# A change to a kernel

A Trainium2 kernel in raw Bass. Each change is traced through the code before it is run; then its result is given, and at the end why.

## The inputs

From the reference program:

~~~python
kernel_name = 'mk_decoder_preln_d1_seqx_r4_095a4c'
~~~

The reference program's inputs, by name, type and shape:

~~~text
x: float32 [4, 1024, 256]
ctx_1024: float32 [4, 77, 256]
L0_attn_qkv_w: float32 [768, 256]
L0_attn_qkv_b: float32 [768]
L0_attn_out_w: float32 [256, 256]
L0_attn_out_b: float32 [256]
L0_xattn_Wq: float32 [256, 256]
L0_xattn_bq: float32 [256]
L0_xattn_Wk: float32 [256, 256]
L0_xattn_bk: float32 [256]
L0_xattn_Wv: float32 [256, 256]
L0_xattn_bv: float32 [256]
L0_xattn_Wo: float32 [256, 256]
L0_xattn_bo: float32 [256]
L0_ffn_W_router: float32 [256, 8]
L0_ffn_b_router: float32 [8]
L0_ffn_W1: float32 [8, 256, 1024]
L0_ffn_b1: float32 [8, 1024]
L0_ffn_W2: float32 [8, 1024, 256]
L0_ffn_b2: float32 [8, 256]
~~~

## The kernel

This version passes the check below. Parts that the changes do not touch are left out, as marked.

~~~python
from collections import Counter
from contextlib import ExitStack
import numpy as np
import concourse.bass as bass
from concourse import mybir
F32 = mybir.dt.float32
F32R = mybir.dt.float32r
F16 = mybir.dt.float16
BF16 = mybir.dt.bfloat16
I32 = mybir.dt.int32
ALU = mybir.AluOpType
ACT = mybir.ActivationFunctionType
AX = mybir.AxisListType
P = 128
NB, S, D = 4, 1024, 256
NH, DH = 16, 16
CTX = 77
NE, FF = 8, 1024
TOPK = 2
EPS = 1e-5
NT = S // P
DC = D // P
FC = FF // P
BANK = 512
NCH = S // BANK
HG = 4
NG = NH // HG
LAST = NB * NG - 1
TOK = NB * S
NTT = TOK // P
NBLK = (TOK * TOPK) // P + NE - 1
REGION = TOK + P
NIDLE = NE - 1
NROW = NE * REGION + NIDLE * P
VW = DH + 1
CT = 32
TOKEN, CODE, SECOND, MORE = range(D, D + 4)
SENT = D + 4
NSUB = S // (2 * P)
NPART = 3
PAIRS = [(0, 0), (0, 1), (0, 2), (1, 0), (1, 1), (2, 0)]
SPECIAL = len(PAIRS) * DH
MAX_ROW = SPECIAL + 4 * NSUB
ROWS = MAX_ROW + NPART
TWO_ONES = float(np.array(0x3F803F80, np.uint32).view(np.float32))
NSET = 3
NSCORE, NMAX, NBACK = 3, 2, 2
AV_BANK = NSCORE + NMAX + NBACK
NPROB = 8
UNITS = HG * NCH * NT
LEAD = 14
PACE_DONE = (4.0, 3.6, 3.6, 4.4)
PACE_NEXT = (2.4, 2.4, 2.4, 0.0)
MOST = 12
NX, NY, NW = 4, 2, 3
EARLY = ((NB - 1) * S * TOPK - NE * (P - 1)) // P
TABLES = ((0, EARLY), (EARLY, NBLK))
TABLE_PARTS = 6
WHOLE, FORE, AFT = (0, NT), (0, NT // 2), (NT // 2, NT)
EMPTIED = {"max": "maxed", "max_turn": "nrow", "turn": "turned", "proj": "rest", "vproj": "values",
# ... lines 61 to 63 left out
PARTS = {"proj": (DC, 10), "vproj": (2, 11), "out": (2, 11), "cross": (2, 18), "cross_out": (2, 16), "logits": (2, 12)}
class Plan:
    def __init__(self):
        self.steps = []
        self.rings = {"max": [], "back": []}
        self.place = {}
        self.free = {}
        self.number = {}
        self.counts = Counter()
        self.after = {}
        self.open = False
    def add(self, *step):
        self.counts[step[0]] += 1
        self.number[step] = self.counts[step[0]]
        self.steps.append(step)
        self.fills(step)
    def fills(self, step):
        if step[0] in EMPTIED and step not in self.place:
            ring = self.ring(step)
            self.place[step] = len(ring)
            ring.append(step)
    def ring(self, step):
        return self.rings["max" if step[0] == "max" else "back"]
    def parts(self, step):
        return PARTS.get(step[0], (1, 0))[0]
    def add_part(self, i, *step):
        self.open = i < self.parts(step) - 1
        if not self.open:
            self.add(*step)
        else:
            self.fills(step)
            self.steps.append(("part", i, *step))
    def upto(self, *step):
        return self.number[step]
    def bank(self, *step):
        if step[0] == "max":
            return NSCORE + self.place[step] % NMAX
        return NSCORE + NMAX + self.place[step] % NBACK
    def emptier(self, *step):
        ring = self.ring(step)
        at = self.place[step] - (NMAX if step[0] == "max" else NBACK)
        return (EMPTIED[ring[at][0]], *ring[at][1:]) if at >= 0 else None
def pause(steps):
    for _ in range(steps):
        yield 0
def plan():
    p = Plan()
    add = p.add
    users = {"done": [None, None], "next": [None, None]}
    def in_parts(*step):
        for i in range(p.parts(step)):
            p.add_part(i, *step)
            if i < p.parts(step) - 1:
                yield PARTS[step[0]][1]
# ... lines 118 to 122 left out
        add("aggr", which, b, tiles)
        add("rstd", which, b, tiles)
# ... lines 125 to 130 left out
    def turn(which, b, tiles):
        mine = users["next" if which == "pre" else "done"]
        for c in range(DC):
            for four in range(tiles[0] // 4, tiles[1] // 4):
                if c == 0 and mine[four]:
                    p.free["turned", which, b, c, four] = mine[four]
                add("turn", which, b, c, four)
                add("turned", which, b, c, four)
                yield 6
        yield 0
# ... lines 141 to 148 left out
        for mo in range(DC):
# ... lines 150 to 161 left out
        for two in range(NT // 2):
# ... lines 163 to 166 left out
    def stage_out(b, mo):
        yield from pause(5)
        add("stage", b, mo)
        yield from pause(4)
        split.add((b, mo))
        spread_when_ready()
# ... lines 173 to 179 left out
        for which in range(2):
# ... lines 181 to 184 left out
        for mo in range(DC):
# ... lines 186 to 205 left out
        yield from turn("on", b, tiles)
        for two in twos:
# ... lines 208 to 211 left out
        yield from layer_norm("mid", b, tiles)
# ... lines 213 to 215 left out
        yield from turn("mid", b, tiles)
# ... lines 217 to 225 left out
        for two in twos:
# ... lines 227 to 261 left out
        add("rows", b, tiles)
# ... lines 263 to 275 left out
    def table(which):
        for i in range(TABLE_PARTS):
            add("table", which, i)
            yield 0
    def turn_block(n):
        add("xi_turn", n)
        add("xi_turned", n)
    def up_half(n, half):
        add("up", n, half)
        add(("hid_fore", "hid_aft")[half], n)
# ... lines 286 to 305 left out
    def done_batches():
        yield from context_products()
        for b in range(1, NB):
            while now["ended"] < NG * b:
                yield 0
            yield from complete(b - 1, WHOLE)
        while ("on", LAST, 0) not in p.number:
            yield 0
        yield from complete(NB - 1, FORE)
    def next_batches():
        for b in range(1, NB):
            while now["ended"] < NG * (b - 1):
                yield 0
            yield from prepare(b)
    def spread_when_ready():
        while now["spread"] < NB * NG:
            G = now["spread"]
            if (G >= NSET and now["ended"] <= G - NSET) or (G // NG, G % NG * HG // 8) not in split:
                return
            add("spread", G)
            now["spread"] += 1
    def row_maxima(G):
        for hh in range(HG):
            for qt in range(NT):
                for kc in range(NCH):
                    add("max", G, hh, qt, kc)
                    add("maxed", G, hh, qt, kc)
                    now["maxima"] += 1
                    yield
        add("nmax", G)
        placing.append(row_place(G))
    def row_place(G):
        yield from pause(3)
        add("max_turn", G)
        yield
        add("nrow", G)
        add("max_rows", G)
    def all_maxima():
        for G in range(1, NB * NG):
            while now["spread"] <= G:
                yield
            yield from row_maxima(G)
    def finish(G, ch):
        add("av", G, ch)
        yield from pause(2)
        add("av_turn", G, ch)
        yield
        add("on", G, ch)
    def step_on(parts):
        if parts and not p.open and next(parts[0], "end") == "end":
            parts.pop(0)
    now = {"unit": 0, "ended": 0, "spread": 0, "maxima": 0}
    placing, closing, staging = [], [], []
    split = set()
    done = done_batches()
    coming = next_batches()
    opening = prepare(0)
    for _ in range(NT // 2 + 3):
        next(opening)
    add("fill")
    add("specials")
    next(done)
    while not split:
        next(opening)
    add("late_in")
    for i, _ in enumerate(row_maxima(0)):
        next(done if i % 2 else opening, None)
    for _ in opening:
# ... lines 374 to 394 left out
    for G in range(NB * NG):
        def unit(ch, kt, hh):
            add("score", G, ch, kt, hh)
            add("exp", G, ch, kt, hh)
            now["unit"] += 1
            late = now["unit"] + UNITS + LEAD - now["maxima"]
            for _ in range(min(late, 2)):
                next(maxima, None)
            step_on(placing)
            step_on(staging)
# ... lines 405 to 441 left out
    for _ in table(1):
        next(work)
    assert ("load", EARLY) not in p.number
    for _ in work:
        pass
    return p
PREFETCH = {LAST - 3: [("w2", n) for n in range(4)], LAST - 2: [("w2", n) for n in range(4, 8)],
            LAST - 1: [("b1", None), ("b2", None)]}
NWEIGHTS = sum(len(parts) for parts in PREFETCH.values())
def build(nc, t):
    p = plan()
    with ExitStack() as ctx:
        names = ["x0_in0", "x0_in1", "x0_in2", "x0_in3", "x_in", "x_next", "proj_in", "special_in", "special_out", "late_in",
                 "context_in", "max_rows", "stored", "scattered", "idle_zeroed", "weights_in", "added",
                 "first_set", "filled", "chain", "specials_rounded", "q_specials", "k_ones", "staged0", "staged1", "slopes_done", "zeroed", "route_in"]
        names += [f"spread{i}" for i in range(NSET)]
        names += [f"slots_in{i}" for i in range(NX)]
        names += [f"w1_in{i}" for i in range(NW)]
        names = sorted({*names, *p.counts})
        sem = {n: ctx.enter_context(nc.semaphore(n)) for n in names}
        ps = ctx.enter_context(nc.psum_tensor("ps", [P, 8, BANK], F32))
        dram = lambda name, shape: nc.dram_tensor(name, shape, F32, kind="Internal").ap()
        rows_in = dram("expert_rows", [NROW, SENT])
        kspec_dram = nc.dram_tensor("key_special_rows", [NH * DH, S], BF16, kind="Internal").ap()
        qspec_dram = nc.dram_tensor("query_special_rows", [DH, S], BF16, kind="Internal").ap()
        stage = nc.dram_tensor("parts_of_rows", [2, 2, NPART, D, S], BF16, kind="Internal").ap()
        sb = lambda name, shape, dt=F32: ctx.enter_context(nc.sbuf_tensor(name, shape, dt))
# ... lines 469 to 475 left out
        with ExitStack() as stack:
            sb = lambda name, shape, dt=F32: stack.enter_context(nc.sbuf_tensor(name, shape, dt))
            split = [[sb(f"{a}_part{n}", [P, DC, S], BF16) for a in "qk"] for n in range(NPART)]
# ... lines 479 to 487 left out
                qa[i], ka[i] = (sb(f"stacked_{a}{i}", [P, HG, S], BF16) for a in "qk")
# ... lines 489 to 493 left out
            on = sb("on", [P, NT, D])
# ... lines 495 to 505 left out
            ctx_keys = sb("ctx_keys", [P, NB, DC, CTX])
            ctx_vals = sb("ctx_vals", [CTX, NB, D])
            ctx_bias = sb("ctx_bias", [1, NB, CTX])
# ... lines 509 to 515 left out
            earlier, every = sb("earlier", [P, P]), sb("every", [P, P])
# ... lines 517 to 520 left out
            upto = sb("upto", [P, NT + 1, NE])
# ... lines 522 to 525 left out
        with ExitStack() as stack:
            sb = lambda name, shape, dt=F32: stack.enter_context(nc.sbuf_tensor(name, shape, dt))
# ... lines 528 to 556 left out
        NC = NB * CTX
        cw = [xn[:, 2 * i:2 * i + 2, 0:D] for i in range(3)]
        cx = xr[:, 0:NB, :]
        cT, kT, vT = (flat(xT[:, :, :])[:, n * DC * NC:(n + 1) * DC * NC].rearrange("p (c n) -> p c n", c=DC) for n in range(3))
        cbias = [sc[:, 1, 2 * i:2 * i + 2] for i in range(3)]
        pT_of = lambda b, four: av[0:CTX, :] if (b, four) == (NB - 1, NCH - 1) else pT[:, :]
        spread_in = lambda G: 16 * (2 * len(PAIRS) + 1) * (G // NSET + 1)
        staged_in = lambda b: 16 * 2 * NPART * (b + 1)
        attend_of = lambda G, ch, kt: (G * NCH + ch) * NT + kt + 1
        unit_of = lambda G, ch, kt, hh: ((G * NCH + ch) * NT + kt) * HG + hh
        n_scatters = lambda b: 16 * TOPK * NT * (b + 1)
        last_of = lambda tiles: tiles[1] - 1
        av_before = lambda G, ch: p.upto("av", *((G, 0) if ch else (G - 1, NCH - 1)))
        block = ctx.enter_context(nc.Block())
        @block.sync
        def _(e):
            for i in range(NT // 2):
                e.dma_start(xr_next[:, 2 * i:2 * i + 2, :], x_rows(0)[:, 2 * i:2 * i + 2, :]).then_inc(sem[f"x0_in{i}"], 16)
            e.dma_start(ident[:, :], t["c_ident"]).then_inc(sem["proj_in"], 16)
            e.dma_start(wqkv[:, :, :], t["wqkv"].rearrange("(c p) n -> p c n", p=P)).then_inc(sem["proj_in"], 16)
            e.dma_start(bqk[:, :, :], t["bqk"]).then_inc(sem["proj_in"], 16)
            e.dma_start(bv_all[:, :], t["bv"].broadcast_to([P, D])).then_inc(sem["proj_in"], 16)
            for kind, *k in p.steps:
                if kind == "specials":
# ... lines 581 to 583 left out
                    e.dma_start(slope_in, t["c_slopes"].broadcast_to([P, NH])).then_inc(sem["special_in"], 16)
                    e.wait_ge(sem["specials_rounded"], 2)
                    e.dma_start(kspec_dram.rearrange("(a p) n -> p a n", p=P), kround).then_inc(sem["special_out"], 16)
                    e.dma_start(qspec_dram, qround).then_inc(sem["special_out"], 16)
                    e.wait_ge(sem["special_out"], 32)
                    e.wait_ge(sem["k_ones"], 1)
                    for i in range(NSET):
                        for hh in range(HG):
                            e.dma_start(qa[i][SPECIAL:MAX_ROW, hh, :], qspec_dram).then_inc(sem["q_specials"], 16)
                elif kind == "late_in":
                    e.dma_start(wo[:, :, :], t["wo"].rearrange("(c p) n -> p c n", p=P)).then_inc(sem["late_in"], 16)
                    e.dma_start(bo_all[:, :], t["bo"].broadcast_to([P, D])).then_inc(sem["late_in"], 16)
# ... lines 596 to 600 left out
                elif kind == "route_setup":
                    e.wait_ge(sem["zeroed"], 1)
                    for n in range(NIDLE):
                        e.dma_start(rows_in[NE * REGION + n * P:NE * REGION + (n + 1) * P, :], no_rows[:, :]).then_inc(sem["idle_zeroed"], 16)
                    e.dma_start(t["out"][TOK:TOK + P, :], no_rows[:, 0:D]).then_inc(sem["idle_zeroed"], 16)
                elif kind == "spread":
                    G, = k
                    b, g, i = G // NG, G % NG, G % NSET
                    mo = g * HG // 8
                    e.wait_ge(sem[f"staged{mo}"], staged_in(b))
                    if G >= NSET:
                        e.wait_ge(sem["attend"], attend_of(G - NSET, NCH - 1, NT - 1))
                    if G == 0:
                        e.wait_ge(sem["k_ones"], 1)
                        e.wait_ge(sem["special_out"], 32)
                        e.wait_ge(sem["slopes_done"], 1)
                    heads = slice(g * HG * DH, (g + 1) * HG * DH)
                    by_row = lambda rows: rows.rearrange("(h d) n -> d h n", d=DH)
                    for j, (of_q, of_k) in enumerate(PAIRS):
                        rows = slice(DH * j, DH * (j + 1))
                        e.dma_start(qa[i][rows, :, :], by_row(stage[b % 2, 0, of_q, heads, :])).then_inc(sem[f"spread{i}"], 16)
                        e.dma_start(ka[i][rows, :, :], by_row(stage[b % 2, 1, of_k, heads, :])).then_inc(sem[f"spread{i}"], 16)
                    e.dma_start(ka[i][SPECIAL:MAX_ROW, :, :], by_row(kspec_dram[heads, :])).then_inc(sem[f"spread{i}"], 16)
                elif kind == "stage":
                    b, mo = k
                    e.wait_ge(sem["high"], p.upto("high", b, mo, 1, NCH - 1))
                    e.wait_ge(sem["mid"], p.upto("mid", b, mo, 1, NCH - 1))
                    e.wait_ge(sem["low"], p.upto("low", b, mo, 1, NCH - 1))
                    if b >= 2 and mo == 0:
                        for G in range(NG * (b - 2), NG * (b - 1)):
                            e.wait_ge(sem[f"spread{G % NSET}"], spread_in(G))
                    for n in range(NPART):
                        for a in range(2):
                            e.dma_start(stage[b % 2, a, n, mo * P:(mo + 1) * P, :], split[n][a][:, mo, :]).then_inc(sem[f"staged{mo}"], 16)
                elif kind == "max_rows":
                    G, = k
                    e.wait_ge(sem["nrow"], G + 1)
                    for n in range(NPART):
                        e.dma_start(qa[G % NSET][MAX_ROW + n:MAX_ROW + n + 1, :, :], nparts[:, n, :]).then_inc(sem["max_rows"], 16)
                elif kind == "store":
                    b, tiles = k
                    e.wait_ge(sem["add2"], p.upto("add2", b, last_of(tiles) // 2))
                    e.dma_start(out_rows(b)[:, part_of(tiles), :], xr[:, part_of(tiles), :]).then_inc(sem["stored"], 16)
                elif kind == "prefetch" and k[0] in PREFETCH:
                    G, = k
                    for made in range(LAST - NG + 1, LAST + 1):
                        e.wait_ge(sem[f"spread{made % NSET}"], spread_in(made))
                    e.wait_ge(sem["attend"], attend_of(G, NCH - 1, NT - 1))
                    e.wait_ge(sem["vproj"], p.upto("vproj", NB - 1, NT // 2 - 1))
                    for name, n in PREFETCH[G]:
# ... lines 651 to 681 left out
        def _(e):
            def side_bank(*step, first=True):
                before = p.emptier(*step)
                if before and first:
                    e.wait_ge(sem[before[0]], p.upto(*before))
                return p.bank(*step)
            for kind, *k in p.steps:
# ... lines 689 to 711 left out
                elif kind == "attend":
                    G, ch, kt = k
                    b, g = G // NG, G % NG
                    if kt == 0 and (G, ch) != (0, 0):
                        e.wait_ge(sem["av"], av_before(G, ch))
                    e.wait_ge(sem["exp"], unit_of(G, ch, kt, HG - 1) + 1)
                    for hh in range(HG):
                        c0 = (g * HG + hh) * VW
# ... lines 720 to 729 left out
                elif kind == "max":
                    G, hh, qt, kc = k
                    g, i = G % NG, G % NSET
                    if (hh, qt, kc) == (0, 0, 0):
                        e.wait_ge(sem[f"spread{i}"], spread_in(G))
                    if G == 0 and (hh, qt, kc) == (0, 0, 0):
                        e.wait_ge(sem["slopes_done"], 1)
                        e.wait_ge(sem["q_specials"], 16 * NSET * HG)
                    bank = side_bank(kind, *k)
                    m = e.matmul(ps[:, bank, :], qa[i][0:MAX_ROW, hh, qt * P:(qt + 1) * P],
                                 ka[i][0:MAX_ROW, hh, kc * BANK:(kc + 1) * BANK], start=True, stop=True)
# ... lines 741 to 744 left out
                elif kind == "max_turn":
                    G, = k
                    e.wait_ge(sem["nmax"], G + 1)
                    bank = side_bank(kind, *k)
                    e.transpose(ps[0:HG * NT, bank, 0:P], nmax[:, :], ident[:, :]).then_inc(sem["max_turn"], 1)
                elif kind == "turn":
                    which, b, c, four = k
# ... lines 752 to 754 left out
                        e.wait_ge(sem["on"], p.upto("on", NG * b + NG - 1, four))
# ... lines 756 to 847 left out
                        e.wait_ge(sem["context_in"], 8 * 16)
# ... lines 849 to 851 left out
                    m.then_inc(sem["c_turn"], 1)
# ... lines 853 to 855 left out
                        e.wait_ge(sem["c_turned"], DC)
# ... lines 857 to 859 left out
                    m.then_inc(sem["kv"], 1)
# ... lines 861 to 863 left out
                        e.wait_ge(sem["kv_made"], 2 * DC)
# ... lines 865 to 867 left out
                    m.then_inc(sem["qk"], 1)
# ... lines 869 to 872 left out
                    m.then_inc(sem["cb"], 1)
# ... lines 874 to 878 left out
                    m.then_inc(sem["cv"], 1)
# ... lines 880 to 921 left out
        def _(e):
            for kind, *k in p.steps:
# ... lines 924 to 935 left out
                elif kind == "norm":
                    which, b, tt = k
                    tiles = WHOLE if which == "pre" or b < NB - 1 else (FORE, AFT)[tt // 4]
                    if tt == tiles[0]:
# ... lines 940 to 942 left out
                        elif which == "mid":
                            e.wait_ge(sem["cv"], NB)
                    i = lane(which)
                    e.activation(normed_of(which)[:, tt, 0:D], rows_of(which)[:, tt, :], ACT.Identity, bias=shift2[i][:, tt:tt + 1],
                                 scale=rstd2[i][:, tt:tt + 1]).then_inc(sem["norm"], 1)
                elif kind == "turned":
# ... lines 949 to 952 left out
                    e.wait_ge(sem["turn"], p.upto("turn", *k))
                    e.activation(turned_of(which)[:, c, four * BANK:(four + 1) * BANK], ps[:, p.bank("turn", *k), :], ACT.Copy).then_inc(sem["turned"], 1)
                elif kind == "high":
                    b, mo, a, ch = k
                    if (mo, a, ch) == (0, 0, 0) and b == 0:
                        e.wait_ge(sem["scale_q"], 1)
                    if (a, ch) == (0, 0) and b:
                        e.wait_ge(sem[f"staged{mo}"], staged_in(b - 1))
                    e.wait_ge(sem["proj"], p.upto("proj", *k))
                    e.activation(split[0][a][:, mo, ch * BANK:(ch + 1) * BANK], ps[:, p.bank("proj", *k), :], ACT.Identity,
                                 bias=bqk[:, a, mo:mo + 1]).then_inc(sem["high"], 1)
                elif kind == "cross_exp":
                    b, tiles = k
                    e.wait_ge(sem["cross_max"], p.upto("cross_max", b, last_of(tiles) // 4))
                    e.activation(sc[:, part_of(tiles), :], sc[:, part_of(tiles), :], ACT.Exp, scale=D ** -0.5).then_inc(sem["cross_exp"], 1)
                elif kind == "p_turned":
                    b, four = k
                    if (b, four) == (NB - 1, NCH - 1):
                        e.wait_ge(sem["av_turn"], NB * NG * NCH)
                    elif p.upto("p_turned", *k) > 1:
                        e.wait_ge(sem["cross_out"], 2 * p.upto("p_turned", *k) - 2)
                    e.wait_ge(sem["p_turn"], p.upto("p_turn", *k))
                    e.activation(pT_of(b, four), ps[0:CTX, p.bank("p_turn", *k), :], ACT.Copy).then_inc(sem["p_turned"], 1)
                elif kind == "weigh_exp":
                    b, tiles = k
                    e.wait_ge(sem["weigh"], p.upto("weigh", b, tiles))
                    e.activation(wt[:, part_of(tiles)], wt[:, part_of(tiles)], ACT.Exp).then_inc(sem["weigh_exp"], 1)
                elif kind == "xi_turned":
                    n, = k
                    e.wait_ge(sem["xi_turn"], n + 1)
                    if n >= 2:
                        e.wait_ge(sem["up"], p.upto("up", n - 2, 1))
                    e.activation(xiT[n % 2][:, :, :].rearrange("p c n -> p (c n)"), ps[:, 0, 0:D], ACT.Copy).then_inc(sem["xi_turned"], 1)
                elif kind == "hid_fore":
                    n, = k
                    if n == 0:
                        e.wait_ge(sem["weights_in"], 16 * NWEIGHTS)
                        e.wait_ge(sem["attend"], attend_of(LAST, NCH - 1, NT - 1))
                    if n in (0, EARLY):
                        e.wait_ge(sem["table"], p.upto("table", n // EARLY, TABLE_PARTS - 1))
# ... lines 993 to 999 left out
        def split_rest(e, kind, b, mo, a, ch):
            n, cols = p.upto("rest", b, mo, a, ch), slice(ch * BANK, (ch + 1) * BANK)
            if kind == "mid":
                if (a, ch) == (0, 0) and b:
                    e.wait_ge(sem[f"staged{mo}"], staged_in(b - 1))
                e.wait_ge(sem["rest"], n)
                e.tensor_copy(split[1][a][:, mo, cols], rest_of[n % 2][:, :]).then_inc(sem["mid"], 1)
            else:
                e.wait_ge(sem["mid"], n)
                e.tensor_tensor(split[2][a][:, mo, cols], rest_of[n % 2][:, :], split[1][a][:, mo, cols], ALU.subtract).then_inc(sem["low"], 1)
        @block.vector
        def _(e):
            links = [0]
            def then(ins):
                links[0] += 1
                ins.then_inc(sem["chain"], 1)
                e.wait_ge(sem["chain"], links[0])
            for i in range(NSET):
                m = e.memset(ka[i][SPECIAL:P, :, :].bitcast(F32), TWO_ONES)
            m.then_inc(sem["k_ones"], 1)
            e.memset(minus_half[:, :], -0.5)
            e.memset(ones_row[:, :], 1.0).then_inc(sem["first_set"], 1)
            for kind, *k in p.steps:
                if kind == "maxed":
                    G, hh, qt, kc = k
                    e.wait_ge(sem["max"], p.upto("max", *k))
                    e.tensor_reduce(rmax[:, G % 2, hh * NT + qt, kc:kc + 1], ps[:, p.bank("max", *k), :], AX.X, ALU.max).then_inc(sem["maxed"], 1)
                elif kind == "nmax":
                    G, = k
                    e.wait_ge(sem["maxed"], HG * NT * NCH * (G + 1))
                    e.tensor_reduce(nmax[:, :], rmax[:, G % 2, :, :], AX.X, ALU.max).then_inc(sem["nmax"], 1)
                elif kind == "nrow":
                    G, = k
                    e.wait_ge(sem["max_turn"], G + 1)
                    if G:
                        e.wait_ge(sem["max_rows"], 16 * NPART * G)
                    then(e.tensor_scalar(nrow[:, :], ps[0:HG * NT, p.bank("max_turn", G), 0:P], -1.0, None, ALU.mult))
                    then(e.tensor_copy(nparts[:, 0, :], nrow[:, :]))
# ... lines 1038 to 1047 left out
                        e.wait_ge(sem["on"], p.upto("on", G, ch) - 1)
# ... lines 1049 to 1053 left out
                        rden[:, :].rearrange("p (t h) -> p t h", h=HG).unsqueeze(3).broadcast_to([P, 4, HG, DH]), ALU.mult).then_inc(sem["on"], 1)
# ... lines 1055 to 1073 left out
                    e.tensor_scalar(varp2[i][:, part_of(tiles)], mv2[i][:, part_of(tiles), 1], EPS, None, ALU.add).then_inc(sem["aggr"], 1)
# ... lines 1075 to 1077 left out
                    e.wait_ge(sem["rstd"], p.upto("rstd", *k))
# ... lines 1079 to 1083 left out
                    e.tensor_copy(kround, kraw).then_inc(sem["specials_rounded"], 1)
                    e.tensor_copy(qround, qraw).then_inc(sem["specials_rounded"], 1)
# ... lines 1086 to 1093 left out
                    e.wait_ge(sem["high"], p.upto("high", *k))
                    if n > 2:
                        e.wait_ge(sem["low"], n - 2)
# ... lines 1097 to 1105 left out
                            e.wait_ge(sem["filled"], 1)
# ... lines 1107 to 1114 left out
                elif kind in ("add1", "add2"):
# ... lines 1116 to 1120 left out
                    rows = flat(xr[:, 2 * two:2 * two + 2, :])
                    e.tensor_tensor(rows, ps[:, p.bank(made, *k), :], rows, ALU.add).then_inc(sem[kind], 1)
                elif kind == "cross_max":
                    b, four = k
                    e.wait_ge(sem["cross"], p.upto("cross", *k))
                    if b and four == 0:
                        e.wait_ge(sem["p_turn"], p.upto("p_turn", b - 1, NCH - 1))
                    fours = slice(4 * four, 4 * four + 4)
                    scv = ps[:, p.bank("cross", *k), 0:4 * CTX].rearrange("p (t j) -> p t j", t=4)
                    then(e.tensor_reduce(smax[:, fours], scv, AX.X, ALU.max))
                    e.tensor_tensor(sc[:, fours, :], scv, smax[:, fours].unsqueeze(2).broadcast_to([P, 4, CTX]), ALU.subtract).then_inc(sem["cross_max"], 1)
                elif kind == "cross_norm":
                    b, tiles = k
# ... lines 1134 to 1136 left out
                    then(e.reciprocal(smax[:, part], ssum[:, part]))
                    e.tensor_tensor(sc[:, part, :], sc[:, part, :], smax[:, part].unsqueeze(2).broadcast_to([P, tiles[1] - tiles[0], CTX]),
                                    ALU.mult).then_inc(sem["cross_norm"], 1)
                elif kind == "c_turned":
                    c, = k
                    e.wait_ge(sem["c_turn"], c + 1)
                    e.tensor_copy(cT[:, c, :], ps[:, p.bank("c_turn", c), 0:NC]).then_inc(sem["c_turned"], 1)
                elif kind == "kv_made":
                    which, mo = k
                    e.wait_ge(sem["kv"], p.upto("kv", *k))
                    e.wait_ge(sem["context_in"], 8 * 16)
                    e.tensor_scalar((kT, vT)[which][:, mo, :], ps[:, p.bank("kv", *k), 0:NC], cbias[which][:, mo:mo + 1], None,
                                    ALU.add).then_inc(sem["kv_made"], 1)
                elif kind == "qk_made":
                    mo, = k
                    e.wait_ge(sem["qk"], mo + 1)
                    e.tensor_copy(ctx_keys[:, :, mo, :], ps[:, p.bank("qk", mo), 0:NC].rearrange("p (b j) -> p b j", b=NB)).then_inc(sem["qk_made"], 1)
                elif kind == "cb_made":
                    e.wait_ge(sem["cb"], 1)
                    e.tensor_copy(ctx_bias[:, :, :].rearrange("p b j -> p (b j)"), ps[0:1, p.bank("cb"), 0:NC]).then_inc(sem["cb_made"], 1)
                elif kind == "cv_made":
                    b, = k
                    e.wait_ge(sem["cv"], b + 1)
                    e.tensor_copy(ctx_vals[:, b, :], ps[0:CTX, p.bank("cv", b), 0:D]).then_inc(sem["cv_made"], 1)
                elif kind == "route_setup":
                    e.wait_ge(sem["late_in"], 7 * 16)
                    e.memset(every[:, :], 1.0)
                    e.memset(count[:, :], 0.0)
                    e.memset(no_rows[:, 0:D], 0.0)
                    e.memset(no_rows[:, CODE:SENT], 0.0)
                    e.tensor_scalar(no_rows[:, TOKEN:TOKEN + 1].bitcast(I32), steps[:, P - 1:P], float(TOK), None, ALU.add).then_inc(sem["zeroed"], 1)
                    e.tensor_scalar(pick_order[:, :], steps[:, 0:NE], -1.0 / P, float(NE), ALU.mult, ALU.add)
                    then(e.tensor_scalar(region[:, :], steps[:, 0:NE], float(REGION // P), None, ALU.mult))
# ... lines 1170 to 1176 left out
                    def pick(which, src):
                        then(e.tensor_reduce(top[which][:, part], src[:, part, :], AX.X, ALU.max))
                        then(e.tensor_tensor(tmp[:, part, :], src[:, part, :], bc(top[which][:, part]), ALU.is_equal))
                        then(e.tensor_tensor(tmp[:, part, :], tmp[:, part, :], be(pick_order[:, :]), ALU.mult))
                        then(e.tensor_reduce(first[:, part], tmp[:, part, :], AX.X, ALU.max))
                        then(e.tensor_tensor(chosen[which][:, part, :], bc(first[:, part]), be(pick_order[:, :]), ALU.is_equal))
# ... lines 1183 to 1221 left out
                        e.tensor_tensor(xn[:, part, MORE], top[0][:, part], top[1][:, part], ALU.subtract).then_inc(sem["rows"], 1)
# ... lines 1223 to 1225 left out
                elif kind == "table":
                    which, i = k
                    n0, n1 = TABLES[which]
                    N = n1 - n0
# ... lines 1230 to 1298 left out
                                           op0=ALU.mult, op1=ALU.add).then_inc(sem["yo"], 1)
        @block.gpsimd
        def _(e):
            for kind, *k in p.steps:
                if kind == "rstd":
                    which, b, tiles = k
                    part = part_of(tiles)
                    if which == "pre" and b == 0:
                        e.wait_ge(sem["first_set"], 1)
                    e.wait_ge(sem["aggr"], p.upto("aggr", *k))
                    i = lane(which)
                    e.tensor_tensor(rstd2[i][:, part], varp2[i][:, part], minus_half[:, part], ALU.pow).then_inc(sem["rstd"], 1)
                elif kind in ("mid", "low") and k[0:2] != [0, 0]:
                    split_rest(e, kind, *k)
                elif kind == "fill":
                    e.memset(vt[0][:, :, :], 1.0)
                    e.memset(vt[1][:, :, :], 1.0).then_inc(sem["filled"], 1)
                elif kind == "specials":
                    e.wait_ge(sem["special_in"], 64)
                    e.wait_ge(sem["proj_in"], 64)
                    e.tensor_copy(ramps[:, :, :], ramp_in)
                    for h in range(NH):
                        m = e.tensor_scalar(slopes[:, h, :], ident[:, :], slope_in[:, h:h + 1], None, ALU.mult)
                    m.then_inc(sem["slopes_done"], 1)
                elif kind == "fetch_next":
                    b, = k
                    e.wait_ge(sem["norm"], p.upto("norm", "pre", b - 1, NT - 1))
                    e.dma_start(xr_next[:, :, :], x_rows(b)).then_inc(sem["x_next"], 16)
                elif kind == "fetch":
                    b, = k
                    if b == 0:
                        e.wait_ge(sem["cv"], NB)
                    else:
                        e.wait_ge(sem["norm"], p.upto("norm", "post", b - 1, NT - 1))
                        e.wait_ge(sem["stored"], 16 * b)
                    e.dma_start(xr[:, :, :], x_rows(b)).then_inc(sem["x_in"], 16)
                elif kind == "context_in":
                    for i, (w, b) in enumerate((("xwk", "xbk"), ("xwv", "xbv"), ("xwq", "xbq"))):
                        e.dma_start(cw[i], t[w].rearrange("(c p) n -> p c n", p=P)).then_inc(sem["context_in"], 16)
                        e.dma_start(cbias[i], t[b]).then_inc(sem["context_in"], 16)
                    e.dma_start(cx[0:CTX, :, :], t["ctx"].rearrange("b c d -> c b d")).then_inc(sem["context_in"], 16)
                    e.dma_start(xwo[:, :, :], t["xwo"].rearrange("(c p) n -> p c n", p=P)).then_inc(sem["context_in"], 16)
                elif kind == "bias1":
                    b, tt = k
# ... lines 1343 to 1346 left out
                elif kind == "bias2":
                    b, tt = k
                    if tt % 4 == 0:
                        e.wait_ge(sem["norm"], p.upto("norm", "mid", b, NT - 1 if b < NB - 1 else tt + 3))
                    e.tensor_tensor(xr[:, tt, :], xr[:, tt, :], xbo_all[:, :], ALU.add).then_inc(sem["bias2"], 1)
                elif kind == "scatter":
                    b, tt, which = k
                    tiles = WHOLE if b < NB - 1 else (FORE, AFT)[tt // 4]
                    if (tt, which) == (tiles[0], 0):
                        e.wait_ge(sem["rows"], p.upto("rows", b, tiles))
                    if (kind, *k) in p.after:
                        e.wait_ge(sem["exp"], p.after[kind, *k])
                    e.indirect_dma_start(rows_in, bass.IndirectOffsetOnAxis(ap=slot[which][:, b * NT + tt:b * NT + tt + 1], axis=0),
                                         xn[:, tt, :], None).then_inc(sem["scattered"], 16)
                elif kind == "added":
                    n, = k
# ... lines 1363 to 1373 left out
def constants():
# ... lines 1375 to 1389 left out
    first = np.tile(np.arange(P, dtype=np.float32)[None, :] * P, (P, 1))
# ... lines 1391 to 1400 left out
def kernel(**inputs):
# ... lines 1402 to 1421 left out
    t = {k: nc.dram_tensor("in_" + k, v.shape, mybir.dt.from_np(v.dtype), kind="ExternalInput").ap()
         for k, v in arrays.items()}
    t["out"] = nc.dram_tensor("out", [TOK + P, D], F32, kind="ExternalOutput").ap()
# ... lines 1425 to 1428 left out
~~~

## The check

Each version is built for the chip and then run in the instruction-level simulator with its race detector on. The run must end, and the outputs must be finite and agree with the reference within bounds. A version can fail by a data race, a semaphore race, a deadlock, NaN or inf, wrong values, a read of memory that it has not written, or a refusal by the build. The simulator fills memory that was never written with NaN and refuses most reads of bytes that still belong to an earlier tile. The race detector takes semaphore waits and drains, with what follows from them, as order. Queue order serves between TensorE's matmuls and transposes, except in the row-tile case below; on another engine it does not order a compute instruction's write after an earlier compute instruction's read, whatever the distance. It also counts as data races, when nothing orders them, two engines on one PSUM bank and 32-partition quadrant, reads included; two matmuls from different row tiles of one tiling mode into one bank and quadrant; and two Pool instructions in which different Q7 cores both read or both write the same 16 partitions, the cores being counted from each operand's start partition. A wait on an engine's compute instruction covers its earlier compute instructions. Most reads of SBUF or PSUM bytes last written under another tensor's name are refused, padding included.

## Change 1, to the kernel above

~~~diff
--- before.py
+++ after.py
@@ -364,9 +364,9 @@
         next(opening)
     add("fill")
     add("specials")
-    next(done)
     while not split:
         next(opening)
+    next(done)
     add("late_in")
     for i, _ in enumerate(row_maxima(0)):
         next(done if i % 2 else opening, None)
@@ -453,7 +453,7 @@
     with ExitStack() as ctx:
         names = ["x0_in0", "x0_in1", "x0_in2", "x0_in3", "x_in", "x_next", "proj_in", "special_in", "special_out", "late_in",
                  "context_in", "max_rows", "stored", "scattered", "idle_zeroed", "weights_in", "added",
-                 "first_set", "filled", "chain", "specials_rounded", "q_specials", "k_ones", "staged0", "staged1", "slopes_done", "zeroed", "route_in"]
+                 "first_set", "filled", "chain", "specials_rounded", "q_specials", "k_ones", "staged0", "staged1", "first_q", "first_k", "slopes_done", "zeroed", "route_in"]
         names += [f"spread{i}" for i in range(NSET)]
         names += [f"slots_in{i}" for i in range(NX)]
         names += [f"w1_in{i}" for i in range(NW)]
@@ -561,15 +561,25 @@
         cbias = [sc[:, 1, 2 * i:2 * i + 2] for i in range(3)]
         pT_of = lambda b, four: av[0:CTX, :] if (b, four) == (NB - 1, NCH - 1) else pT[:, :]
         spread_in = lambda G: 16 * (2 * len(PAIRS) + 1) * (G // NSET + 1)
-        staged_in = lambda b: 16 * 2 * NPART * (b + 1)
+        staged_in = lambda b, mo: 16 * 2 * NPART * (b + mo)
         attend_of = lambda G, ch, kt: (G * NCH + ch) * NT + kt + 1
+        by_row = lambda rows: rows.rearrange("(h d) n -> d h n", d=DH)
         unit_of = lambda G, ch, kt, hh: ((G * NCH + ch) * NT + kt) * HG + hh
         n_scatters = lambda b: 16 * TOPK * NT * (b + 1)
         last_of = lambda tiles: tiles[1] - 1
         av_before = lambda G, ch: p.upto("av", *((G, 0) if ch else (G - 1, NCH - 1)))
+        def wait_staged(e, b, mo):
+            if (b, mo) == (0, 0):
+                e.wait_ge(sem["first_q"], 16 * NPART)
+                e.wait_ge(sem["first_k"], 16 * NPART)
+            else:
+                e.wait_ge(sem[f"staged{mo}"], staged_in(b, mo))
         block = ctx.enter_context(nc.Block())
         @block.sync
         def _(e):
+            def position_rows(i):
+                for hh in range(HG):
+                    e.dma_start(qa[i][SPECIAL:MAX_ROW, hh, :], qspec_dram).then_inc(sem["q_specials"], 16)
             for i in range(NT // 2):
                 e.dma_start(xr_next[:, 2 * i:2 * i + 2, :], x_rows(0)[:, 2 * i:2 * i + 2, :]).then_inc(sem[f"x0_in{i}"], 16)
             e.dma_start(ident[:, :], t["c_ident"]).then_inc(sem["proj_in"], 16)
@@ -586,10 +596,9 @@
                     e.dma_start(kspec_dram.rearrange("(a p) n -> p a n", p=P), kround).then_inc(sem["special_out"], 16)
                     e.dma_start(qspec_dram, qround).then_inc(sem["special_out"], 16)
                     e.wait_ge(sem["special_out"], 32)
+                    position_rows(0)
                     e.wait_ge(sem["k_ones"], 1)
-                    for i in range(NSET):
-                        for hh in range(HG):
-                            e.dma_start(qa[i][SPECIAL:MAX_ROW, hh, :], qspec_dram).then_inc(sem["q_specials"], 16)
+                    e.dma_start(ka[0][SPECIAL:MAX_ROW, :, :], by_row(kspec_dram[0:HG * DH, :])).then_inc(sem["spread0"], 16)
                 elif kind == "late_in":
                     e.dma_start(wo[:, :, :], t["wo"].rearrange("(c p) n -> p c n", p=P)).then_inc(sem["late_in"], 16)
                     e.dma_start(bo_all[:, :], t["bo"].broadcast_to([P, D])).then_inc(sem["late_in"], 16)
@@ -607,20 +616,33 @@
                     G, = k
                     b, g, i = G // NG, G % NG, G % NSET
                     mo = g * HG // 8
-                    e.wait_ge(sem[f"staged{mo}"], staged_in(b))
+                    heads = slice(g * HG * DH, (g + 1) * HG * DH)
+                    if G == 0:
+                        e.wait_ge(sem["first_q"], 16 * NPART)
+                        for j, (of_q, _) in enumerate(PAIRS):
+                            e.dma_start(qa[0][DH * j:DH * (j + 1), :, :], by_row(stage[0, 0, of_q, heads, :])).then_inc(sem["spread0"], 16)
+                        e.wait_ge(sem["first_k"], 16 * NPART)
+                        for j, (_, of_k) in enumerate(PAIRS):
+                            if j % 2 == 0:
+                                e.dma_start(ka[0][DH * j:DH * (j + 1), :, :], by_row(stage[0, 1, of_k, heads, :])).then_inc(sem["spread0"], 16)
+                        continue
+                    if (b, mo) != (0, 0):
+                        e.wait_ge(sem[f"staged{mo}"], staged_in(b, mo))
                     if G >= NSET:
                         e.wait_ge(sem["attend"], attend_of(G - NSET, NCH - 1, NT - 1))
-                    if G == 0:
-                        e.wait_ge(sem["k_ones"], 1)
-                        e.wait_ge(sem["special_out"], 32)
-                        e.wait_ge(sem["slopes_done"], 1)
-                    heads = slice(g * HG * DH, (g + 1) * HG * DH)
-                    by_row = lambda rows: rows.rearrange("(h d) n -> d h n", d=DH)
+                    if G == 1:
+                        e.wait_ge(sem["q_specials"], 16 * HG)
+                        for other in range(1, NSET):
+                            position_rows(other)
                     for j, (of_q, of_k) in enumerate(PAIRS):
                         rows = slice(DH * j, DH * (j + 1))
                         e.dma_start(qa[i][rows, :, :], by_row(stage[b % 2, 0, of_q, heads, :])).then_inc(sem[f"spread{i}"], 16)
                         e.dma_start(ka[i][rows, :, :], by_row(stage[b % 2, 1, of_k, heads, :])).then_inc(sem[f"spread{i}"], 16)
                     e.dma_start(ka[i][SPECIAL:MAX_ROW, :, :], by_row(kspec_dram[heads, :])).then_inc(sem[f"spread{i}"], 16)
+                elif kind == "stage" and k == [0, 0]:
+                    for n, kind in enumerate(("high", "mid", "low")):
+                        e.wait_ge(sem[kind], p.upto(kind, 0, 0, 0, NCH - 1))
+                        e.dma_start(stage[0, 0, n, 0:P, :], split[n][0][:, 0, :]).then_inc(sem["first_q"], 16)
                 elif kind == "stage":
                     b, mo = k
                     e.wait_ge(sem["high"], p.upto("high", b, mo, 1, NCH - 1))
@@ -734,6 +756,8 @@
                         e.wait_ge(sem[f"spread{i}"], spread_in(G))
                     if G == 0 and (hh, qt, kc) == (0, 0, 0):
                         e.wait_ge(sem["slopes_done"], 1)
+                        e.wait_ge(sem["q_specials"], 16 * HG)
+                    elif G == 1 and (hh, qt, kc) == (0, 0, 0):
                         e.wait_ge(sem["q_specials"], 16 * NSET * HG)
                     bank = side_bank(kind, *k)
                     m = e.matmul(ps[:, bank, :], qa[i][0:MAX_ROW, hh, qt * P:(qt + 1) * P],
@@ -957,10 +981,42 @@
                     if (mo, a, ch) == (0, 0, 0) and b == 0:
                         e.wait_ge(sem["scale_q"], 1)
                     if (a, ch) == (0, 0) and b:
-                        e.wait_ge(sem[f"staged{mo}"], staged_in(b - 1))
+                        wait_staged(e, b - 1, mo)
                     e.wait_ge(sem["proj"], p.upto("proj", *k))
                     e.activation(split[0][a][:, mo, ch * BANK:(ch + 1) * BANK], ps[:, p.bank("proj", *k), :], ACT.Identity,
                                  bias=bqk[:, a, mo:mo + 1]).then_inc(sem["high"], 1)
+                elif kind == "stage" and k == [0, 0]:
+                    for n, kind in enumerate(("high", "mid", "low")):
+                        e.wait_ge(sem[kind], p.upto(kind, 0, 0, 1, NCH - 1))
+                        e.dma_start(stage[0, 1, n, 0:P, :], split[n][1][:, 0, :]).then_inc(sem["first_k"], 16)
+                elif kind == "spread" and k == [0]:
+                    e.wait_ge(sem["k_ones"], 1)
+                    e.wait_ge(sem["first_k"], 16 * NPART)
+                    for j, (_, of_k) in enumerate(PAIRS):
+                        if j % 2:
+                            e.dma_start(ka[0][DH * j:DH * (j + 1), :, :], by_row(stage[0, 1, of_k, 0:HG * DH, :])).then_inc(sem["spread0"], 16)
+                elif kind == "c_turned":
+                    c, = k
+                    e.wait_ge(sem["c_turn"], c + 1)
+                    e.activation(cT[:, c, :], ps[:, p.bank("c_turn", c), 0:NC], ACT.Copy).then_inc(sem["c_turned"], 1)
+                elif kind == "kv_made":
+                    which, mo = k
+                    e.wait_ge(sem["kv"], p.upto("kv", *k))
+                    e.wait_ge(sem["context_in"], 8 * 16)
+                    e.activation((kT, vT)[which][:, mo, :], ps[:, p.bank("kv", *k), 0:NC], ACT.Identity,
+                                 bias=cbias[which][:, mo:mo + 1]).then_inc(sem["kv_made"], 1)
+                elif kind == "qk_made":
+                    mo, = k
+                    e.wait_ge(sem["qk"], mo + 1)
+                    e.activation(ctx_keys[:, :, mo, :], ps[:, p.bank("qk", mo), 0:NC].rearrange("p (b j) -> p b j", b=NB),
+                                 ACT.Copy).then_inc(sem["qk_made"], 1)
+                elif kind == "cb_made":
+                    e.wait_ge(sem["cb"], 1)
+                    e.activation(ctx_bias[:, :, :].rearrange("p b j -> p (b j)"), ps[0:1, p.bank("cb"), 0:NC], ACT.Copy).then_inc(sem["cb_made"], 1)
+                elif kind == "cv_made":
+                    b, = k
+                    e.wait_ge(sem["cv"], b + 1)
+                    e.activation(ctx_vals[:, b, :], ps[0:CTX, p.bank("cv", b), 0:D], ACT.Copy).then_inc(sem["cv_made"], 1)
                 elif kind == "cross_exp":
                     b, tiles = k
                     e.wait_ge(sem["cross_max"], p.upto("cross_max", b, last_of(tiles) // 4))
@@ -1001,7 +1057,7 @@
             n, cols = p.upto("rest", b, mo, a, ch), slice(ch * BANK, (ch + 1) * BANK)
             if kind == "mid":
                 if (a, ch) == (0, 0) and b:
-                    e.wait_ge(sem[f"staged{mo}"], staged_in(b - 1))
+                    wait_staged(e, b - 1, mo)
                 e.wait_ge(sem["rest"], n)
                 e.tensor_copy(split[1][a][:, mo, cols], rest_of[n % 2][:, :]).then_inc(sem["mid"], 1)
             else:
@@ -1014,9 +1070,6 @@
                 links[0] += 1
                 ins.then_inc(sem["chain"], 1)
                 e.wait_ge(sem["chain"], links[0])
-            for i in range(NSET):
-                m = e.memset(ka[i][SPECIAL:P, :, :].bitcast(F32), TWO_ONES)
-            m.then_inc(sem["k_ones"], 1)
             e.memset(minus_half[:, :], -0.5)
             e.memset(ones_row[:, :], 1.0).then_inc(sem["first_set"], 1)
             for kind, *k in p.steps:
@@ -1137,27 +1190,6 @@
                     then(e.reciprocal(smax[:, part], ssum[:, part]))
                     e.tensor_tensor(sc[:, part, :], sc[:, part, :], smax[:, part].unsqueeze(2).broadcast_to([P, tiles[1] - tiles[0], CTX]),
                                     ALU.mult).then_inc(sem["cross_norm"], 1)
-                elif kind == "c_turned":
-                    c, = k
-                    e.wait_ge(sem["c_turn"], c + 1)
-                    e.tensor_copy(cT[:, c, :], ps[:, p.bank("c_turn", c), 0:NC]).then_inc(sem["c_turned"], 1)
-                elif kind == "kv_made":
-                    which, mo = k
-                    e.wait_ge(sem["kv"], p.upto("kv", *k))
-                    e.wait_ge(sem["context_in"], 8 * 16)
-                    e.tensor_scalar((kT, vT)[which][:, mo, :], ps[:, p.bank("kv", *k), 0:NC], cbias[which][:, mo:mo + 1], None,
-                                    ALU.add).then_inc(sem["kv_made"], 1)
-                elif kind == "qk_made":
-                    mo, = k
-                    e.wait_ge(sem["qk"], mo + 1)
-                    e.tensor_copy(ctx_keys[:, :, mo, :], ps[:, p.bank("qk", mo), 0:NC].rearrange("p (b j) -> p b j", b=NB)).then_inc(sem["qk_made"], 1)
-                elif kind == "cb_made":
-                    e.wait_ge(sem["cb"], 1)
-                    e.tensor_copy(ctx_bias[:, :, :].rearrange("p b j -> p (b j)"), ps[0:1, p.bank("cb"), 0:NC]).then_inc(sem["cb_made"], 1)
-                elif kind == "cv_made":
-                    b, = k
-                    e.wait_ge(sem["cv"], b + 1)
-                    e.tensor_copy(ctx_vals[:, b, :], ps[0:CTX, p.bank("cv", b), 0:D]).then_inc(sem["cv_made"], 1)
                 elif kind == "route_setup":
                     e.wait_ge(sem["late_in"], 7 * 16)
                     e.memset(every[:, :], 1.0)
@@ -1299,6 +1331,10 @@
                                            op0=ALU.mult, op1=ALU.add).then_inc(sem["yo"], 1)
         @block.gpsimd
         def _(e):
+            for i in range(NSET):
+                m = e.memset(ka[i][SPECIAL:P, :, :].bitcast(F32), TWO_ONES)
+            m.then_inc(sem["k_ones"], 1)
+            e.wait_ge(sem["k_ones"], 1)
             for kind, *k in p.steps:
                 if kind == "rstd":
                     which, b, tiles = k
@@ -1333,6 +1369,7 @@
                         e.wait_ge(sem["stored"], 16 * b)
                     e.dma_start(xr[:, :, :], x_rows(b)).then_inc(sem["x_in"], 16)
                 elif kind == "context_in":
+                    e.wait_ge(sem["spread0"], spread_in(0))
                     for i, (w, b) in enumerate((("xwk", "xbk"), ("xwv", "xbv"), ("xwq", "xbq"))):
                         e.dma_start(cw[i], t[w].rearrange("(c p) n -> p c n", p=P)).then_inc(sem["context_in"], 16)
                         e.dma_start(cbias[i], t[b]).then_inc(sem["context_in"], 16)
~~~

### Trace

1. The diff in order.
 - Plan: the first `next(done)` moves behind `while not split`.
 - Names: `first_q`, `first_k` are added.
 - Helpers: `staged_in(b, mo)`, `by_row`, `wait_staged`, `position_rows`.
 - Sync `specials`: qa[0] position rows now, ka[0] special rows on `spread0`.
 - Sync `spread`: a G=0 branch, and position rows 1 and 2 at G=1. Sync `stage` [0,0]: q parts only.
 - PE `max`: the `q_specials` thresholds.
 - ACT: `wait_staged`, k parts of stage, odd ka rows of spread 0, and the five context evacuations (semaphores `c_turned` to `cv_made`, PSUM back banks, cT, kT, vT, ctx_*).
 - Gpsimd `split_rest`: `wait_staged`.
 - Vector: loses the ones memset and the evacuations.
 - Gpsimd: gains the memset of ka[0..2][96:128] and a self wait; `context_in` waits on `spread0`.

2. Plan order. `opening` advances until `split.add((0, 0))`; in the same resumption `spread_when_ready` adds spread 0 and spread 1 (G=2 needs mo=1). Then `next(done)` runs once. Both generators enter `row_maxima(0)` having advanced as far as before, so only the first chunk of `context_products` changes place. That chunk is left out. Any `context_in` in it now stands after spread 0.

3. Is the wait of `context_in` on `spread0` reachable? spread_in(0) = 16·(12+1)·1 = 208. Contributions: ka specials in `specials` 16; sync q rows 6·16 = 96; sync even k rows j=0,2,4 48; ACT odd j=1,3,5 48. The total is 208. Each contributor stands earlier in the plan, and gpsimd's own earlier duties come before it. Mid and low of (0,0) are not on gpsimd, since `k[0:2] != [0, 0]` excludes them. No cycle forms.

4. Can other increments of `spread0` stand in for missing ones? The next are those of G=3, issued after `attend_of(0, ...)`, which follows PE's wait for 208. Both the PE and gpsimd waits therefore mean all thirteen DMAs. For G=3, spread_in(3) = 416, and the set gains a full 13·16 again.

5. Staging counts. Staged0 is not raised for b=0, so b=1 brings it to 96 = staged_in(1,0), b=3 to 288 = staged_in(3,0). Staged1 gets 96 at b=0 = staged_in(0,1) and 384 at b=3. For first_q and first_k three DMAs each give 48. ACT and gpsimd, before overwriting split for b=1, mo=0, call `wait_staged(e, 0, 0)`, which waits for both 48s. That orders the writes behind both readers.

6. Source readiness. Sync waits on high, mid and low up to (0,0,0,1) before each q part; ACT waits up to (0,0,1,1) before each k part, its own `high` included. The wait for (a, ch) = (0,1) also covers (0,0), whose guard makes it the first. Could gpsimd's `mid` increments meet mid ≥ 2? Its first needs `rest` number 5, produced on the vector queue after the vector's mids of (0,0), so no. The loops rebind `kind` only after the branch is chosen, and `k` is a list, so `k == [0, 0]` and `k == [0]` match.

7. DRAM readers. Sync waits on first_q and first_k at G=0, so G=1's skipped wait is already covered. G=2 has mo=1 and waits for staged1 ≥ 96. ACT's reads for G=0 follow first_k. At b=2 the stage rewrite waits spread0 ≥ 208 first, which includes ACT's reads.

8. Lost waits at G=0: k_ones, special_out, slopes_done. Sync already waited on the first two in `specials`. Does the last protect scratch lying inside qa or ka? The old code wrote qa rows 96 to 111 without slopes_done, over the full free extent, and memset ka rows 96 to 127 at the start without any wait on special_in. `slope_in` is loaded over P partitions, so lying in either would already have raced. PE still waits for slopes_done before the first max. This one leaves nothing open.

9. Position rows. Set 0: HG = 4 DMAs give 64, and PE waits 64 at G=0. Sync waits for 64 before issuing eight more, so the later ones cannot meet PE's first wait. At G=1 PE waits 192, covering sets 1 and 2; G=2 follows on the PE queue.

10. Ones. The gpsimd memset has start 96 and 32 partitions, fp32 view, SBUF: a legal memset. The pattern 0x3F803F80 is an ordinary fp32 value. Cores counted from partition 96 differ from those of a 0-based operand; `e.wait_ge(sem["k_ones"], 1)` orders the last memset, and so all three, before any other Pool instruction. The Trainium skill's GPSIMD Engine Reference says successive Pool instructions are no barrier between cores, and a completion wait is what is required. For DMAs, ka[0] special rows wait k_ones on sync; ka[1] and ka[2] follow on that sequencer; ACT waits k_ones itself. Rows 112 to 114 of ka still hold ones before PE reads them, since spread completion follows k_ones.

11. Evacuations on ACT. The skill's PSUM page allows ScalarE to read PSUM at any dtype and warns of two engines in one bank × quadrant. `side_bank` makes PE wait on the emptier by semaphore name, and names and counts are unchanged, so PE and ACT do not meet in a back bank. Vector's next read of that bank follows a later PE write behind the same wait. Outputs are SBUF fp32; the bias is a [P,1] SBUF slice; Copy and Identity compute what copy and add did.

12. Operands for those. cbias and weights come under `context_in` ≥ 128, eight DMAs, awaited by ACT in `kv_made`. Vector's later write of sc follows `cross`, which PE issues after awaiting the kv results. The whole group moved together, so a PE wait on one still covers earlier ones, and ring reuse makes PE await every emptier before cross work. ACT's later writes into xn and xT follow PE's `cv`, awaited in `cv_made` and, for xn, again in `norm` "mid"; the guards in `turned` are left out. ACT waits on PE only for steps earlier in the plan, so moving the engine creates no forward wait.

13. Remaining. Transposing DMAs are absent, so DMAs issued from ACT raise no exclusivity question. `first_set` still precedes gpsimd's use of minus_half. Two extra semaphores are small growth. Context loads only move later, so scratch they may overwrite is no less safe.

14. Weighing: no fault was found. The riskiest new access is ACT's DMA into ka[0] beside sync's, sharing `spread0`; it is closed by the exact total of 208 and by ACT's waits on `k_ones` and `first_k`. The residual doubt is the unseen first chunk of `context_products` and the unseen guards in `turned`. The forecast is a pass.

Verdict before the run: it passes the check (chance of passing: 83 in 100).

### Result

The version passed the check. It also gave the right result on a Trainium2 chip.

## Why change 1 passed

A near version failed with a data race:

~~~text
RaceCondition: Serialization hazard (Pool instruction with Q7 core 0 writing SBUF partitions 96-111 then Pool instruction with Q7 core 6 writing SBUF partitions 96-111): the earlier instruction is Pool instruction #7 and engine Pool is only synchronized with Pool instructions through #4 when the current instruction issues; two Q7 cores both reading, or both writing, the same 16 SBUF partitions at the same time can corrupt data and hang the Pool engine (seen on trn2 hardware). Make the Pool engine wait for the earlier instruction's completion before it issues the current one.
Earlier instruction:
[cut]
~~~

From that version to this one:

~~~diff
--- before.py
+++ after.py
@@ -1335,4 +1335,5 @@
                 m = e.memset(ka[i][SPECIAL:P, :, :].bitcast(F32), TWO_ONES)
             m.then_inc(sem["k_ones"], 1)
+            e.wait_ge(sem["k_ones"], 1)
             for kind, *k in p.steps:
                 if kind == "rstd":
~~~

The weakest place is the memset of ones that moved to the Pool engine: `e.memset(ka[i][SPECIAL:P, :, :].bitcast(F32), TWO_ONES)`. SPECIAL is 6·16 = 96, so the operand starts at partition 96 and covers 96 to 127. Counted from that start, Q7 core 0 writes partitions 96–111. A Pool instruction whose operand starts at partition 0 writes the same partitions with core 6. The three memsets share one start and so one core map, but the Pool work after them does not.

`e.wait_ge(sem["k_ones"], 1)` on the Pool queue waits for the last memset, which covers all three, before any other Pool instruction issues.

The near version lacks only that line. Its message names exactly this pair: core 0, then core 6, both writing 96–111, with Pool not synchronized through the earlier instruction #7. The earlier one is likely the last memset and the later one a start-0 write such as `rstd`; the printed text is cut before naming them.

The rule comes from the message and the check's terms. The GPSIMD page adds that consecutive Pool instructions are no barrier between Q7 cores. Before the change the memsets ran on the Vector engine, so they could not form this pair with a Pool instruction.

The trace in hindsight. The forecast was right. Step 10 decided it: it noted that "Cores counted from partition 96 differ from those of a 0-based operand" and closed the hazard with the Pool wait on `k_ones`. The recounts hold: 16 + 96 + 48 + 48 = 208, eight context DMAs give 128, staged1 ends at 384, `q_specials` at 64 and 192.

Step 14 ranked the shared `spread0` semaphore as riskiest; the near run shows that the Pool wait was at least as critical. Steps 2, 8, 11 and 12 leaned on left-out lines: the first chunk of `context_products`, where `slope_in` lies, PE's `side_bank` calls before the context matmuls, its waits before `cross`, and the guards in `turned`. The pass settles those doubts for the checker, and the chip run gave the right result.

To carry over. When a memset or other write with a nonzero start partition moves onto the Pool engine, count the Q7 cores from that start, and look for a completion wait on the Pool queue before the next Pool instruction that reaches the same partitions from a different start.
